# A change to a kernel

A Trainium2 kernel in raw Bass. Each change is traced through the code before it is run; then its result is given, and at the end why.

## The inputs

From the reference program:

~~~python
kernel_name = 'mk_adaln_d2_jaxref_r8_d7e0b1'
~~~

The reference program's inputs, by name, type and shape:

~~~text
L0_attn_x: float32 [1, 2048, 128]
L0_attn_W_q: float32 [128, 128]
L0_attn_W_dkv: float32 [128, 32]
L0_attn_W_uk: float32 [32, 128]
L0_attn_W_uv: float32 [32, 128]
L0_attn_W_o: float32 [128, 128]
L0_attn_ln_gamma: float32 [32]
L0_attn_ln_beta: float32 [32]
L0_ffn_Wr: float32 [8, 128]
L0_ffn_W1: float32 [8, 128, 512]
L0_ffn_W2: float32 [8, 512, 128]
L0_c: float32 [1, 128]
L0_wmod: float32 [128, 768]
L1_attn_Wq: float32 [16, 8, 8]
L1_attn_Wk: float32 [16, 8, 8]
L1_attn_Wv: float32 [16, 8, 8]
L1_attn_Wo: float32 [128, 128]
L1_ffn_gate_w: float32 [8, 128]
L1_ffn_expert_gate: float32 [8, 352, 128]
L1_ffn_expert_up: float32 [8, 352, 128]
L1_ffn_expert_down: float32 [8, 128, 352]
L1_ffn_shared_gate: float32 [352, 128]
L1_ffn_shared_up: float32 [352, 128]
L1_ffn_shared_down: float32 [128, 352]
L1_c: float32 [1, 128]
L1_wmod: float32 [128, 768]
~~~

## The kernel

This version passes the check below. Parts that the changes do not touch are left out, as marked.

~~~python
import numpy as np
import concourse.bass as bass
from concourse import mybir
from concourse.alu_op_type import AluOpType as ALU
from contextlib import ExitStack
F32 = mybir.dt.float32
BF = mybir.dt.bfloat16
U32 = mybir.dt.uint32
I32 = mybir.dt.int32
ACT = mybir.ActivationFunctionType
AX = mybir.AxisListType
P = 128
T = 2048
D = 128
H, HD = 16, 8
TILES = T // P
CH = 512
NC4 = T // CH
TPC = CH // P
# ... lines 20 to 24 left out
SCALE = float(1 / np.sqrt(np.float32(HD)))
GH = 4
NG = H // GH
RT = P // GH
ONE = HD
MXBUF = 3
PB = 3
ROWS0 = 2 * T
RTILES1 = 2 * T // P + E8 - 1
# ... lines 34 to 36 left out
PACK = [("consts", C_W), ("wq0", D), ("wdkv", LAT), ("wo0", D), ("wo1", D), ("wr0", E8), ("wr1", E8), ("w1small", 3 * HD)]
W_PACK = sum(w for _, w in PACK)
W_MOD = 2 + 12 * D
UNITS = [(g, Q) for Q in (1, 0, 2, 3) for g in range(NG - 1)] + [(NG - 1, Q) for Q in (3, 2, 1, 0)]
# ... lines 41 to 44 left out
def max_tiles(g, Q):
    return [(g, Q, j, qb, c) for qb in range(TPC) for c in range(Q + 1) for j in range(GH)]
def max_width(m):
    return CH if m[4] < m[1] else (m[3] + 1) * P
def step_off(s):
    return max(0, STEPS[s][2] * P - STEPS[s][1] * CH)
def on_diagonal(s):
    return STEPS[s][2] >= TPC * STEPS[s][1]
def schedule():
    maxes = [(u, m) for u, (g, Q) in enumerate(UNITS) for m in max_tiles(g, Q)]
    last_max = [max(k for k, (x, _) in enumerate(maxes) if x == u) for u in range(NU)]
    lat = .15
    pe = dve = act = 0.
    rows = [0.] * GH
# ... lines 59 to 66 left out
    while k < len(maxes) or s < NST or a < NST or chores:
# ... lines 68 to 93 left out
        elif what == "scores":
            off = step_off(s)
            pe = max(t + .1, pe) + .06
            rows[2 * half] = rows[2 * half + 1] = done = pe + (CH - off) / 1200
            if on_diagonal(s):
                pe = done = max(rows) + .2
                rows = [done] * GH
            act = max(act, done + lat) + .05 + 2 * (CH - off) * .000833
# ... lines 102 to 108 left out
        elif what == "values":
            pe = max(t, pe)
            rows = [pe + (CH - step_off(a)) / 1200 + .05] * GH
# ... lines 112 to 120 left out
        else:
# ... lines 122 to 124 left out
            rows = [pe] * GH
# ... lines 126 to 134 left out
            else:
                dve = max(dve, pe + lat) + {"norm": .55, "out": 2.5}[kind]
                free[b] = dve
                if kind == "norm":
                    normed[UNITS[x][1]] += 1
                    if normed[UNITS[x][1]] == NG:
# ... lines 141 to 145 left out
AT = {x: k for k, x in enumerate(ROT)}
USES = [len(range(b, NROT, MXBUF)) for b in range(MXBUF)]
TURN_NO = {x: n for n, x in enumerate(x for kind, x in ROT if kind == "turn")}
class Count:
    def __init__(self, sem):
        self.sem, self.value = sem, 0
# ... lines 152 to 154 left out
def setup(nc, m, dram):
    with ExitStack() as ctx:
# ... lines 157 to 164 left out
        with nc.Block() as block:
            @block.sync
            def _(sp):
# ... lines 168 to 172 left out
                for dst, key in ((m.cosT, "cos"), (m.sinT, "sin")):
                    sp.dma_start(dst[:], bass.AP(dram[key].tensor, 0, [[0, 2 * H], [T, HD // 2], [1, T]])).then_inc(m.sem("tables"), 16)
# ... lines 175 to 180 left out
            def _(pe):
                pe.wait_ge(bc_done, 2)
                for l in range(2):
                    for i, part in enumerate((0, 1, 3, 4)):
                        mm = pe.matmul(m.bank[0][:, 4 * l + i:4 * l + i + 1], wmod(l, part), scol[:, l:l + 1], start=True, stop=True)
                mm.then_inc(cols_ready, 1)
                for l in range(2):
                    for i, part in enumerate((2, 5)):
# ... lines 189 to 191 left out
            def _(g):
                g.memset(m.KT[:], 1.).then_inc(pool_set, 1)
                g.memset(m.VS[:], 0.).then_inc(pool_set, 1)
                g.wait_ge(pool_set, 2)
                g.memset(m.VS[:, :, :, HD:HD + 1], 1.).then_inc(pool_set, 1)
            @block.vector
            def _(v):
# ... lines 199 to 202 left out
                for src, dst in ((m.wq, m.wqr), (m.wuk, m.wukr)):
                    a = src.rearrange("p (h u d) -> p h u d", u=2, d=HD // 2)
                    b = dst[:].rearrange("p (h u d) -> p h u d", u=2, d=HD // 2)
                    v.tensor_scalar(b[:, :, 0], a[:, :, 1], -1., None, ALU.mult).then_inc(weights_ready, 1)
                    v.tensor_copy(b[:, :, 1], a[:, :, 0]).then_inc(weights_ready, 1)
                for i in range(3):
                    v.tensor_tensor(m.w1bd[:, i].rearrange("p (h e) -> p h e", e=HD),
                                    m.consts[:, C_BD:C_BD + P].rearrange("p (h e) -> p h e", e=HD),
                                    m.w1small[:, i:i + 1, :].to_broadcast([P, H, HD]), ALU.mult).then_inc(weights_ready, 1)
                v.tensor_copy(m.identb[:], m.consts[:, C_ID:C_ID + P]).then_inc(weights_ready, 1)
                v.tensor_copy(m.maskTb[:], m.consts[:, C_MT:C_MT + P]).then_inc(weights_ready, 1)
                v.memset(m.maskN[:, 0:CH - P], 0.).then_inc(weights_ready, 1)
                v.tensor_copy(m.maskN[:, CH - P:], m.consts[:, C_MN:C_MN + P]).then_inc(weights_ready, 1)
# ... lines 216 to 222 left out
                v.tensor_scalar(s2, m.bank[1][:], 0., 2., ALU.is_ge, ALU.mult).then_inc(gates.sem, 1)
                v.wait_ge(gates.sem, gates.next(5))
                v.tensor_scalar(s2, s2, -1., None, ALU.add).then_inc(gates.sem, 1)
                v.wait_ge(gates.sem, gates.next())
                v.tensor_tensor(g2, m.bank[1][:], s2, ALU.mult).then_inc(gates.sem, 1)
                v.wait_ge(gates.sem, gates.next())
                v.tensor_scalar(g2, g2, .25, None, ALU.max).then_inc(gates.sem, 1)
                v.wait_ge(gates.sem, gates.next())
                v.tensor_tensor(m.gates[:].rearrange("p a d -> p (a d)"), g2, s2, ALU.mult).then_inc(gates.sem, 1)
                v.wait_ge(gates.sem, gates.next())
                for l in range(2):
                    v.tensor_tensor(m.wo[l], m.wo[l], m.gates[:, 2 * l], ALU.mult).then_inc(weights_ready, 1)
def reciprocal_root(v, act_done, count, a, root, y, t):
    v.wait_ge(act_done[0], act_done[1])
    v.reciprocal(y, root).then_inc(count.sem, 1)
    v.wait_ge(count.sem, count.next())
    v.tensor_tensor(t, y, y, ALU.mult).then_inc(count.sem, 1)
    v.wait_ge(count.sem, count.next())
    v.tensor_tensor(t, t, a, ALU.mult).then_inc(count.sem, 1)
    v.wait_ge(count.sem, count.next())
    v.tensor_scalar(t, t, -.5, 1.5, ALU.mult, ALU.add).then_inc(count.sem, 1)
    v.wait_ge(count.sem, count.next())
    v.tensor_tensor(y, y, t, ALU.mult).then_inc(count.sem, 1)
    v.wait_ge(count.sem, count.next())
class LayerNorm:
    def __init__(self, nc, ctx, m, n, xn):
        self.xn, self.taken = xn, 0
        self.roots = (0, NC4, NC4 + 1, 2 * NC4 + 1)[n]
        sb = lambda name, s: ctx.enter_context(nc.sbuf_tensor(f"{name}_ln{n}", s, F32))
        self.m, self.base = m, n * NC4
        self.st, self.mv = sb("st", [P, TILES, 6]), sb("mv", [P, TILES, 2])
        self.a, self.root, self.y, self.t = (sb(k, [P, TILES]) for k in "a root y t".split())
        self.chain, self.var_ready, self.root_done, self.xn_ready = m.ln_chain, m.sem("ln_var"), m.sem("ln_root"), m.sem("ln_xn")
    def stats(self, v, c):
        m, k = self.m, self.chain
        for b in range(c * TPC, (c + 1) * TPC):
            v.bn_stats(self.st[:, b], m.x[:, b]).then_inc(k.sem, 1)
        v.wait_ge(k.sem, k.next(TPC))
        for b in range(c * TPC, (c + 1) * TPC):
            v.bn_aggr(self.mv[:, b], self.st[:, b]).then_inc(k.sem, 1)
        v.wait_ge(k.sem, k.next(TPC))
        v.tensor_scalar(self.a[:, c * TPC:(c + 1) * TPC], self.mv[:, c * TPC:(c + 1) * TPC, 1], EPS, None, ALU.add).then_inc(self.var_ready, 1)
        self.taken += 1
        v.wait_ge(self.var_ready, self.base + self.taken)
    def take_root(self, act, c=None):
        n, cs = (NC4, slice(0, TILES)) if c is None else (c + 1, slice(c * TPC, (c + 1) * TPC))
        act.wait_ge(self.var_ready, self.base + n)
        act.activation(self.root[:, cs], self.a[:, cs], ACT.Sqrt).then_inc(self.root_done, 1)
    def invert(self, v, c=None):
        cs = slice(0, TILES) if c is None else slice(c * TPC, (c + 1) * TPC)
        self.roots += 1
        reciprocal_root(v, (self.root_done, self.roots), self.chain, self.a[:, cs], self.root[:, cs], self.y[:, cs], self.t[:, cs])
    def normalise(self, v, c):
        m = self.m
        for b in range(c * TPC, (c + 1) * TPC):
            v.tensor_scalar(self.xn[:, b], m.x[:, b], self.mv[:, b, 0:1], self.y[:, b:b + 1], ALU.subtract, ALU.mult).then_inc(self.xn_ready, 1)
    def wait_chunk(self, pe, c):
        pe.wait_ge(self.xn_ready, TPC * (self.base + c + 1))
def project(nc, m, L, dram):
    with ExitStack() as ctx:
        sb = lambda name, s, d=F32: ctx.enter_context(nc.sbuf_tensor(f"{name}_pj{L}", s, d))
        hT = sb("hT", [P, T])
        qf = [sb(f"qf{i}", [P, T]) for i in range(2)]
        xn = sb("xn", [P, TILES, D])
        ln = LayerNorm(nc, ctx, m, 2 * L, xn)
        if L == 0:
            tmp = [sb(f"tmp{i}", [P, CH]) for i in range(2)]
            cen, sq, latn = (sb(k, [P, TILES, LAT]) for k in ("cen", "sq", "latn"))
            latT = sb("latT", [LAT, T])
            mean, a, root, y, t = (sb(k, [P, TILES]) for k in ("mean", "a", "root", "y", "t"))
            steps = [(i, c) for i in range(2) for c in range(NC4)]
        else:
            got = sb("got", [P, TILES, 2, D])
            steps = [(i, c) for c in range(NC4) for i in range(2)]
        names = "turned ht_ready lat_ready lat_var lat_root latn_ready latT_turned latT_ready v_ready v_out proj_ready proj_used".split()
# ... lines 298 to 304 stand in the diff
        s8, s4 = NS * L, NC4 * L
        product = (lambda n: (bank[5], bank[7])[n % 2]) if L == 0 else (lambda n: bank[4 + n % 4])
        rotated = lambda n: (bank[6], bank[0])[n % 2]
        v_bank = lambda c: bank[1 + c] if L == 0 else bank[c]
        ident = m.consts[:, C_ID:C_ID + P]
        cols = lambda c: slice(c * CH, (c + 1) * CH)
        with nc.Block() as block:
            @block.sync
            def _(sp):
                if L == 1:
# ... lines 315 to 335 stand in the diff
                    i, c = steps[n]
                    rhs = (latT if i and L == 0 else hT)[:, cols(c)]
                    if L == 0:
                        if n >= 2:
                            pe.wait_ge(proj_used, n - 1)
                        pe.matmul(rotated(n), (m.wqr, m.wukr)[i][:], rhs, start=True, stop=True)
                        mm = pe.matmul(product(n), (m.wq, m.wuk)[i], rhs, start=True, stop=True)
                    else:
                        if n >= 4:
                            pe.wait_ge(flat_ready[i], s4 + c - 1)
                        mm = pe.matmul(product(n), m.w1bd[:, i], rhs, start=True, stop=True)
                    mm.then_inc(proj_ready, 1)
                def values(c):
                    for t4 in range(TPC):
                        b = c * TPC + t4
                        mm = pe.matmul(v_bank(c)[:, t4 * P:(t4 + 1) * P], (latT if L == 0 else hT)[:, b * P:(b + 1) * P],
                                       m.wuv if L == 0 else m.w1bd[:, 2], start=True, stop=True)
                    mm.then_inc(v_ready, 1)
                for c in range(NC4):
                    ln.wait_chunk(pe, c)
                    for t4 in range(TPC):
                        mm = pe.transpose(bank[c][:, t4 * P:(t4 + 1) * P], xn[:, c * TPC + t4], ident)
                    mm.then_inc(turned, 1)
                    pe.wait_ge(ht_ready, s4 + c + 1)
                    if L == 0:
                        for b in range(c * TPC, (c + 1) * TPC):
                            mm = pe.matmul(bank[4][:, b * LAT:(b + 1) * LAT], hT[:, b * P:(b + 1) * P], m.wdkv, start=True, stop=True)
                        mm.then_inc(lat_ready, 1)
                    else:
                        heads(2 * c)
                        heads(2 * c + 1)
                        values(c)
                if L == 0:
                    heads(0)
                    heads(1)
                    pe.wait_ge(latn_ready, 1)
                    for c in range(NC4):
                        for t4 in range(TPC):
                            mm = pe.transpose(bank[1 + c][0:LAT, t4 * P:(t4 + 1) * P], latn[:, c * TPC + t4], ident)
                        mm.then_inc(latT_turned, 1)
                    for c in range(NC4):
                        pe.wait_ge(latT_ready, c + 1)
                        values(c)
                    for n in range(2, NS):
                        heads(n)
            @block.scalar
            def _(act):
                def flat_q(c):
                    act.wait_ge(proj_ready, s8 + 2 * c + 1)
                    act.copy(qf[0][:, cols(c)], product(2 * c)).then_inc(flat_ready[0], 1)
                def v_rows(c):
                    act.wait_ge(v_ready, s4 + c + 1)
                    act.copy(m.VS[:, c * TPC:(c + 1) * TPC, :, 0:HD],
                             v_bank(c).rearrange("p (b h d) -> p b h d", h=H, d=HD)).then_inc(v_out, 1)
                ln.take_root(act, 0)
                for c in range(NC4):
                    if c + 1 < NC4:
                        ln.take_root(act, c + 1)
                    act.wait_ge(turned, s4 + c + 1)
                    act.activation(hT[:, cols(c)], bank[c], ACT.Identity, bias=m.modc[:, 4 * L:4 * L + 1],
                                   scale=m.modc[:, 4 * L + 1:4 * L + 2]).then_inc(ht_ready, 1)
                    if L == 1:
                        flat_q(c)
                        v_rows(c)
                if L == 0:
                    act.wait_ge(lat_var, 1)
                    act.activation(root[:], a[:], ACT.Sqrt).then_inc(lat_root, 1)
                    for c in range(NC4):
                        act.wait_ge(latT_turned, c + 1)
                        act.activation(latT[:, cols(c)], bank[1 + c][0:LAT], ACT.Identity, bias=m.lngb[:, 1:2],
                                       scale=m.lngb[:, 0:1]).then_inc(latT_ready, 1)
                    act.wait_ge(m.sem("pool_set"), 3)
                    for c in range(NC4):
                        v_rows(c)
            @block.vector
            def _(v):
                def rope(n):
                    i, c = steps[n]
                    if n:
                        v.wait_ge(flat_ready[steps[n - 1][0]], steps[n - 1][1] + 1)
                    v.wait_ge(proj_ready, n + 1)
                    v.tensor_tensor(tmp[0][:], product(n), m.cosT[:, cols(c)], ALU.mult).then_inc(chain.sem, 1)
                    v.tensor_tensor(tmp[1][:], rotated(n), m.sinT[:, cols(c)], ALU.mult).then_inc(proj_used, 1)
                    v.wait_ge(chain.sem, chain.next())
                    v.wait_ge(proj_used, n + 1)
                    v.tensor_tensor(qf[i][:, cols(c)], tmp[0][:], tmp[1][:], ALU.add).then_inc(flat_ready[i], 1)
                def flat_k(c):
                    v.wait_ge(proj_ready, s8 + 2 * c + 2)
                    v.tensor_copy(qf[1][:, cols(c)], product(2 * c + 1)).then_inc(flat_ready[1], 1)
# ... lines 425 to 429 left out
                if L == 0:
# ... lines 431 to 445 left out
                    v.tensor_reduce(a[:], sq[:], AX.X, ALU.add).then_inc(chain.sem, 1)
                    v.wait_ge(chain.sem, chain.next())
                    v.tensor_scalar(a[:], a[:], 1 / LAT, EPS, ALU.mult, ALU.add).then_inc(lat_var, 1)
                    v.wait_ge(lat_var, 1)
                    reciprocal_root(v, (lat_root, 1), chain, a[:], root[:], y[:], t[:])
                    v.tensor_tensor(latn[:], cen[:], y[:].unsqueeze(2).to_broadcast([P, TILES, LAT]), ALU.mult).then_inc(latn_ready, 1)
                    v.wait_ge(m.sem("tables"), 32)
                    for n in range(NS):
                        rope(n)
                else:
                    for c in range(NC4):
                        ln.invert(v, c)
                        ln.normalise(v, c)
                        if c:
                            flat_k(c - 1)
                        if c + 1 < NC4:
                            chunk_in(c + 1)
                    flat_k(NC4 - 1)
def load_rows(sp, m, L, dram, got):
    for c in range(NC4):
        sp.dma_start(got[:, c * TPC:(c + 1) * TPC].rearrange("p b i d -> p b (i d)"),
                     dram[f"eo{L}"][0:2 * T].rearrange("(b p i) d -> p b (i d)", p=P, i=2)[:, c * TPC:(c + 1) * TPC]).then_inc(m.sem(f"rows_back{c}"), 16)
def add_rows(v, m, L, c, got):
    added = m.sem("cb_added")
    v.wait_ge(m.sem(f"rows_back{c}"), 16 * (L + 1))
    for i in range(2):
        xs = m.x[:, c * TPC:(c + 1) * TPC]
        v.tensor_tensor(xs, xs, got[:, c * TPC:(c + 1) * TPC, i], ALU.add).then_inc(added, 1)
        v.wait_ge(added, 2 * (L * NC4 + c) + i + 1)
def attention(nc, m, L, dram, weight_loads, ln):
    with ExitStack() as ctx:
        sb = lambda name, s, d=F32: ctx.enter_context(nc.sbuf_tensor(f"{name}_at{L}", s, d))
        QT, KT, VS = m.QT, m.KT, m.VS
        probs = sb("probs", [P, PB, GH, CH])
        avs = sb("avs", [P, 2, CH])
        mxp = sb("mxp", [P, 2, TPC * GH, NC4])
        mx = sb("mx", [P, 2, TPC * GH])
        shrow = sb("shrow", [GH, 2, CH])
        junk = sb("junk", [P, MXBUF, CH])
        att, attT, rec = sb("att", [P, TILES, H, HD]), sb("attT", [P, CH]), sb("rec", [P, 2, TPC, GH])
        st, mxb, avb = m.st, m.mxb, m.avb
        s_ = m.sem
        weights_in, heads_in = s_("weights_in"), [s_(f"heads_in{c}") for c in range(NC4)]
        st_ready = [s_(f"st_ready{i}") for i in range(2)]
        exp_done = [s_(f"exp_done{i}") for i in range(2)]
        shift_set = [s_(f"shift_set{i}") for i in range(2)]
        mx_free = [s_(f"mx_free{b}") for b in range(MXBUF)]
        av_done, av_free, max_final, mx_ready, shift_row, rec_ready = (s_(n) for n in (
            "av_done", "av_free", "max_final", "mx_ready", "shift_row", "rec_ready"))
        RB, SB, UB = L * NROT, L * NST, L * NU
        row = lambda j, n: slice(RT * j, RT * j + n)
        def released(k):
            return mx_free[k % MXBUF], L * USES[k % MXBUF] + k // MXBUF + 1
        with nc.Block() as block:
            @block.sync
            def _(sp):
                loads = list(weight_loads)
                for n, u in enumerate(x for kind, x in ROT if kind == "turn"):
                    g, Q = UNITS[u]
                    sp.wait_ge(shift_row, UB + n + 1)
                    sp.dma_start(QT[ONE:P:RT, g, Q * CH:(Q + 1) * CH], shrow[:, n % 2]).then_inc(shift_set[n % 2], 16)
                    if n > 1:
                        for dst, src in loads[:2]:
                            sp.dma_start(dst, src).then_inc(weights_in, 16)
                        del loads[:2]
                sp.wait_ge(weights_in, 16 * m.weights_total)
            @block.tensor
            def _(pe):
                def rotate(k):
                    kind, x = ROT[k]
                    buf = mxb[k % MXBUF]
                    if L or k >= MXBUF:
                        pe.wait_ge(mx_free[k % MXBUF], L * USES[k % MXBUF] + k // MXBUF)
                    if kind == "max":
                        g, Q, j, qb, c = x
# ... lines 521 to 527 stand in the diff
                        pe.wait_ge(max_final, UB + x + 1)
                        for qb in range(TPC):
                            mm = pe.transpose(buf[0:GH, qb * P:(qb + 1) * P], mx[:, x % 2, qb * GH:(qb + 1) * GH], m.consts[:, C_ID:C_ID + P])
                        mm.then_inc(mx_ready, 1)
                    elif kind == "norm":
                        pe.wait_ge(av_free, UB + x + 1)
                        for qb in range(TPC):
                            mm = pe.transpose(buf[:, qb * P:(qb + 1) * P], avs[:, x % 2, qb * P:(qb + 1) * P], m.consts[:, C_ID:C_ID + P])
                        mm.then_inc(mx_ready, 1)
                    elif kind == "attT":
                        for g in range(NG):
                            pe.wait_ge(*released(AT["norm", UNITS.index((g, x))]))
                        for qb in range(TPC):
                            mm = pe.transpose(buf[:, qb * P:(qb + 1) * P], att[:, x * TPC + qb].rearrange("p h d -> p (h d)"),
                                              m.consts[:, C_ID:C_ID + P])
                        mm.then_inc(mx_ready, 1)
                    else:
                        pe.wait_ge(*released(AT["attT", x]))
                        for qb in range(TPC):
                            mm = pe.matmul(buf[:, qb * P:(qb + 1) * P], attT[:, qb * P:(qb + 1) * P], m.wo[L], start=True, stop=True)
                        mm.then_inc(mx_ready, 1)
                def scores(s, half):
                    g, Q, kb = STEPS[s]
                    off = step_off(s)
                    if kb == 0 and half == 0:
                        n = TURN_NO[UNIT[s]]
                        pe.wait_ge(shift_set[n % 2], 16 * (L * NU // 2 + n // 2 + 1))
                    if SB + s:
                        pe.wait_ge(exp_done[half], SB + s)
                    for y in range(2):
                        j = 2 * half + y
                        mm = pe.matmul(st[half][:, y, off:CH], KT[row(j, HD + 1), g, kb * P:(kb + 1) * P],
                                       QT[row(j, HD + 1), g, Q * CH + off:(Q + 1) * CH], start=True, stop=True, tile_position=(RT * j, 0),
                                       skip_group_check=on_diagonal(s))
                    if on_diagonal(s):
                        for y in range(2):
                            mm = pe.matmul(st[half][:, y, off:off + P], m.identb[:], m.maskTb[:], start=False, stop=True, skip_group_check=True)
                    mm.then_inc(st_ready[half], 1)
                def values(s):
                    g, Q, kb = STEPS[s]
                    off = step_off(s)
                    if kb == 0 and UB + UNIT[s]:
                        pe.wait_ge(av_free, UB + UNIT[s])
                    for half in range(2):
                        pe.wait_ge(exp_done[half], SB + s + 1)
                    for j in range(GH):
                        mm = pe.matmul(avb[row(j, RT), off:CH], VS[:, kb, GH * g + j, :], probs[:, s % PB, j, off:CH],
                                       start=kb == 0, stop=kb == TPC * Q + 3, tile_position=(0, RT * j), skip_group_check=True)
                    mm.then_inc(av_done, 1)
                for item in PE_ORDER:
                    if item[0] == "rot":
                        rotate(item[1])
                    elif item[0] == "values":
                        values(item[1])
                    else:
                        scores(item[1], item[2])
            @block.scalar
            def _(act):
                def exponent(s, half):
                    off = step_off(s)
                    if half == 0 and SB + s >= PB:
                        act.wait_ge(av_done, SB + s - PB + 1)
                    act.wait_ge(st_ready[half], SB + s + 1)
                    act.activation(probs[:, s % PB, 2 * half:2 * half + 2, off:CH], st[half][:, :, off:CH], ACT.Exp,
                                   scale=SCALE).then_inc(exp_done[half], 1)
                def evacuate(u):
                    act.wait_ge(av_done, SB + FIRST[u + 1])
                    if u >= 2:
                        act.wait_ge(mx_ready, RB + AT["norm", u - 2] + 1)
                    act.copy(avs[:, u % 2, :], avb[:]).then_inc(av_free, 1)
                def turned(k):
                    kind, x = ROT[k]
                    buf, free = mxb[k % MXBUF], mx_free[k % MXBUF]
                    act.wait_ge(mx_ready, RB + k + 1)
                    if kind == "attT":
                        act.copy(attT[:], buf[:]).then_inc(free, 1)
                    else:
# ... lines 605 to 607 left out
                        act.copy(shrow[:, n % 2], buf[0:GH, :]).then_inc(shift_row, 1)
# ... lines 609 to 618 left out
            def _(v):
                for k, (kind, x) in enumerate(ROT):
# ... lines 621 to 624 left out
                    if kind == "max":
                        g, Q, j, qb, c = x
                        u, w = UNITS.index((g, Q)), max_width(x)
                        dst = mxp[:, u % 2, qb * GH + j, c:c + 1]
                        if c < Q:
                            ins = v.tensor_reduce(dst, buf[:, 0:w], AX.X, ALU.max)
                        else:
                            ins = v.tensor_tensor_reduce(junk[:, k % MXBUF, 0:w], buf[:, 0:w], m.maskN[:, CH - w:], 1.0, -3e38,
                                                         ALU.add, ALU.max, dst)
                        ins.then_inc(free, 1)
                        if (qb, c, j) == (TPC - 1, Q, GH - 1):
                            for y in range(MXBUF):
                                last = max(i for i, r in enumerate(ROT[:k + 1]) if i % MXBUF == y and r[0] == "max")
                                v.wait_ge(*released(last))
                            v.tensor_reduce(mx[:, u % 2, :], mxp[:, u % 2, :, 0:Q + 1], AX.X, ALU.max, negate=True).then_inc(max_final, 1)
                    elif kind == "norm":
                        g, Q = UNITS[x]
                        sums = buf[:].rearrange("p (q j c) -> p q j c", j=GH, c=32)
                        v.reciprocal(rec[:, x % 2], sums[:, :, :, HD]).then_inc(rec_ready, 1)
                        v.wait_ge(rec_ready, UB + x + 1)
                        v.tensor_tensor(att[:, TPC * Q:TPC * Q + TPC, GH * g:GH * g + GH], sums[:, :, :, 0:HD],
                                        rec[:, x % 2].unsqueeze(3).to_broadcast([P, TPC, GH, HD]), ALU.mult).then_inc(free, 1)
# ... lines 647 to 651 left out
def route(nc, m, L, dram, ln):
    with ExitStack() as ctx:
# ... lines 654 to 669 left out
        s4 = L * NC4
# ... lines 671 to 674 left out
        with nc.Block() as block:
            @block.tensor
            def _(pe):
# ... lines 678 to 683 left out
                for c in range(NC4):
                    if c + 1 < NC4:
                        turn(c + 1)
                    pe.wait_ge(ht_ready, s4 + c + 1)
# ... lines 688 to 694 left out
            def _(act):
                ln.take_root(act)
                for c in range(NC4):
                    act.wait_ge(turned, s4 + c + 1)
                    act.activation(hT[:, c * CH:(c + 1) * CH], m.bank[c][:], ACT.Identity, bias=m.modc[:, 4 * L + 2:4 * L + 3],
# ... lines 700 to 709 left out
            def _(v):
# ... lines 711 to 798 left out
                for i, oh in enumerate((oh1, oh2)):
# ... lines 800 to 809 left out
def scatter_rows(g, m, L, dram):
    pos_ready, scattered = m.sem("rt_pos"), m.sem("rt_scattered")
    for i in range(2):
# ... lines 813 to 815 left out
        for b in range(TILES):
            g.indirect_dma_start(out=dram[f"perm{L}"], out_offset=bass.IndirectOffsetOnAxis(ap=m.pos[:, i, b:b + 1], axis=0),
                                 in_=m.rows[:, i, b], in_offset=None).then_inc(scattered, 16)
    g.wait_ge(scattered, (L + 1) * 32 * 16)
def experts0(nc, m, dram, w1, w2):
    with ExitStack() as ctx:
# ... lines 822 to 824 left out
        hT = [sb(f"hTf{i}", [P, CH]) for i in range(2)]
        hid = [sb(f"hid{i}", [P, TPC, CH]) for i in range(2)]
        eo = [sb(f"eo{i}", [P, TPC, D]) for i in range(2)]
        loaded, slot_ready, stored = [m.sem(f"f0_loaded{i}") for i in range(4)], m.sem("f0_slot"), [m.sem(f"f0_stored{i}") for i in range(2)]
# ... lines 829 to 832 left out
        with nc.Block() as block:
# ... lines 834 to 841 left out
            def _(g):
                for e in range(E8):
                    g.wait_ge(loaded[e % 4], 16 * (e // 4 + 1))
                    if e >= 2:
                        g.wait_ge(stored[e % 2], 16 * TPC * (e // 2))
                    g.tensor_copy(slot[e % 2][:], rows[e % 4][:, :, D]).then_inc(slot_ready, 1)
                    g.wait_ge(slot_ready, e + 1)
                    for t4 in range(TPC):
                        g.wait_ge(eo_ready, e * TPC + t4 + 1)
                        g.indirect_dma_start(out=dram["eo0"], out_offset=bass.IndirectOffsetOnAxis(ap=slot[e % 2][:, t4:t4 + 1], axis=0),
                                             in_=eo[e % 2][:, t4], in_offset=None).then_inc(stored[e % 2], 16)
                for i in range(2):
                    g.wait_ge(stored[i], 16 * TPC * E8 // 2)
# ... lines 855 to 894 left out
            def _(v):
                for e in range(E8):
                    if e >= 2:
                        v.wait_ge(stored[e % 2], 16 * TPC * (e // 2))
# ... lines 899 to 903 left out
def shared_expert(nc, m, dram, gw, uw, dw):
    with ExitStack() as ctx:
        sb = lambda name, s, d=F32: ctx.enter_context(nc.sbuf_tensor(f"{name}_sh", s, d))
        sg = [sb(f"sg{i}", [P, CH]) for i in range(2)]
        hid = [sb(f"hid{i}", [P, 3, CH]) for i in range(2)]
        tmp = [sb(f"tmp{i}", [P, TPC, D]) for i in range(2)]
        gu_ready, silu_done, hid_ready, down_ready, tmp_ready, x_done = (m.sem("sh_" + n) for n in "gu silu hid down tmp x".split())
        bank, S = m.bank, E8
        with nc.Block() as block:
# ... lines 913 to 916 left out
            def _(pe):
                def down(c):
# ... lines 919 to 921 left out
                    for t4 in range(TPC):
                        for f, (o, w) in enumerate(BLOCKS1):
# ... lines 924 to 926 left out
                for c in range(NC4):
                    for f, (o, w) in enumerate(BLOCKS1):
# ... lines 929 to 931 left out
                        for z, wt in enumerate((gw, uw)):
                            mm = pe.matmul(bank[2 * (n % 2) + z][0:w], wt[:, S, o:o + w], m.hT[:, c * CH:(c + 1) * CH], start=True, stop=True)
# ... lines 934 to 946 left out
            def _(v):
# ... lines 948 to 955 left out
                for n in range(3 * NC4):
                    c, f = divmod(n, 3)
# ... lines 958 to 965 left out
def experts1(nc, m, dram, gw, uw, dw):
    with ExitStack() as ctx:
# ... lines 968 to 976 left out
        loaded, stored = [m.sem(f"f1_loaded{i}") for i in range(4)], [m.sem(f"f1_stored{i}") for i in range(4)]
# ... lines 978 to 982 left out
        with nc.Block() as block:
            @block.sync
            def _(sp):
                def load(n, z, q):
                    sp.dma_start(rows[z][:], dram["perm1"][bass.ds(n * P, P)]).then_inc(loaded[z], 16)
                for n in range(4):
                    load(n, n, 0)
                for n in range(4):
# ... lines 991 to 993 left out
                    load(n + 4, n, 1)
                with sp.Fori(1, Q4 - 2) as i:
                    for z in range(4):
# ... lines 997 to 999 left out
                        load(4 * i + 4 + z, z, i + 1)
                for n in range(4 * Q4 - 8, N - 4):
# ... lines 1002 to 1004 left out
                    load(n + 4, n % 4, n // 4 + 1)
            @block.gpsimd
            def _(g):
                def meta(z, q, reused=True):
                    if reused:
                        g.wait_ge(stored[z], 16 * q)
# ... lines 1011 to 1014 left out
                def store(n, z):
                    g.wait_ge(slot_ready, n + 1)
                    g.wait_ge(eo_ready, n + 1)
                    g.sem_inc(passed, 1)
                    g.indirect_dma_start(out=dram["eo1"], out_offset=bass.IndirectOffsetOnAxis(ap=slot[z][:, 0:1], axis=0),
                                         in_=eo[z][:], in_offset=None).then_inc(stored[z], 16)
                for z in range(2):
                    meta(z, 0, False)
                for n in range(4):
# ... lines 1024 to 1027 left out
                    store(n, n)
                with g.Fori(1, Q4 - 1) as i:
                    for z in range(4):
                        meta((z + 2) % 4, i + (z + 2) // 4)
                        store(4 * i + z, z)
                for n in range(4 * Q4 - 4, N):
                    if n + 2 < N:
                        meta((n + 2) % 4, (n + 2) // 4)
                    store(n, n % 4)
                for z in range(4):
                    g.wait_ge(stored[z], 16 * (Q4 - (z >= N % 4)))
            @block.tensor
            def _(pe):
                expert = lambda n: pe.value_load(m.tile_expert[0:1, bass.ds(n, 1)], min_val=0, max_val=E8 - 1)
# ... lines 1042 to 1044 left out
                def gate_up(n, z):
                    e = expert(n)
                    pe.wait_ge(ht_ready, n + 1)
                    pe.matmul(G[z % 2][:, 0:FF1], hT[z % 2][:], gw[:, bass.ds(e, 1), :], start=True, stop=True)
                    pe.matmul(U[z % 2][:, 0:FF1], hT[z % 2][:], uw[:, bass.ds(e, 1), :], start=True, stop=True).then_inc(gu_ready, 1)
                def turn_hidden(n, z, later=True):
# ... lines 1051 to 1053 left out
                    for f, (o, w) in enumerate(BLOCKS1):
                        mm = pe.transpose(X[z % 2][0:w, (f + 1) * P:(f + 2) * P], hid[z % 2][:, o:o + w], ident)
                    mm.then_inc(hid_turned, 1)
                def down(n, z, reused=True):
# ... lines 1058 to 1061 left out
                    for f, (o, w) in enumerate(BLOCKS1):
                        mm = pe.matmul(O[z % 2][:, 0:P], hidT[z % 2][0:w, f], dw[0:w, bass.ds(e, 1), f], start=f == 0, stop=f == 2)
# ... lines 1064 to 1111 left out
            def _(v):
# ... lines 1113 to 1116 left out
                    v.wait_ge(hid_turned, n + 1)
                    v.tensor_copy(hidT[z % 2][:], X[z % 2][:, P:4 * P].rearrange("p (f t) -> p f t", t=P)).then_inc(hidT_ready, 1)
                def finish(n, z, q, reused=True):
                    if reused:
                        v.wait_ge(stored[z % 4], 16 * q)
                    v.wait_ge(down_ready, n + 1)
                    v.wait_ge(weight_ready, n + 1)
                    v.scalar_tensor_tensor(eo[z % 4][:], O[z % 2][:, 0:P], weight[z % 4][:, 0:1], m.gates[:, 3], ALU.mult, ALU.mult).then_inc(eo_ready, 1)
                hidden(0, 0)
                for n in range(1, 6):
                    hidden(n, n)
                    hidden_turned(n - 1, n - 1)
                    if n >= 2:
                        finish(n - 2, n - 2, 0, False)
                with v.Fori(1, Q4 - 1) as i:
                    for z in range(2, 6):
                        hidden(4 * i + z, z)
                        hidden_turned(4 * i + z - 1, z - 1)
                        finish(4 * i + z - 2, z - 2, i)
                for n in range(4 * Q4 - 2, N):
                    hidden(n, n)
                    hidden_turned(n - 1, n - 1)
                    finish(n - 2, n - 2, (n - 2) // 4)
                hidden_turned(N - 1, N - 1)
                finish(N - 2, N - 2, (N - 2) // 4)
                finish(N - 1, N - 1, (N - 1) // 4)
def combine(nc, m, dram, out):
    with ExitStack() as ctx:
        got = ctx.enter_context(nc.sbuf_tensor("got_cb", [P, TILES, 2, D], F32))
        added, written = m.sem("cb_added"), m.sem("cb_written")
        with nc.Block() as block:
            @block.vector
            def _(v):
                for c in range(NC4):
                    add_rows(v, m, 1, c, got)
            @block.sync
            def _(sp):
                load_rows(sp, m, 1, dram, got)
                for c in range(NC4):
                    sp.wait_ge(added, (NC4 + c + 1) * 2)
                    sp.dma_start(out[0].rearrange("(b p) d -> p b d", p=P)[:, c * TPC:(c + 1) * TPC], m.x[:, c * TPC:(c + 1) * TPC]).then_inc(written, 16)
                sp.wait_ge(written, 16 * NC4)
class Memory:
    def __init__(self, nc, ctx):
        sb = lambda n, s, d=F32: ctx.enter_context(nc.sbuf_tensor(n, s, d))
        self.sems = {}
        self.new_sem = lambda n: ctx.enter_context(nc.semaphore(n))
        self.x = sb("x", [P, TILES, D])
        self.QT, self.KT = sb("qt", [P, NG, T]), sb("kt", [P, NG, T])
        self.VS = sb("vs", [P, TILES, H, 32])
        self.pack, self.lpack = sb("pack_sb", [P, W_PACK]), sb("lpack_sb", [LAT, 2 * D + 2])
        at = {}
        o = 0
        for name, w in PACK:
            at[name], o = self.pack[:, o:o + w], o + w
        self.consts, self.wq, self.wdkv = at["consts"], at["wq0"], at["wdkv"]
        self.wo, self.wr = [at["wo0"], at["wo1"]], [at["wr0"], at["wr1"]]
        self.w1small = at["w1small"].rearrange("p (i e) -> p i e", e=HD)
        self.wuk, self.wuv, self.lngb = self.lpack[:, 0:D], self.lpack[:, D:2 * D], self.lpack[:, 2 * D:2 * D + 2]
        self.identb, self.maskTb, self.maskN = sb("identb", [P, P], BF), sb("maskTb", [P, P], BF), sb("maskN", [P, CH])
        self.wqr, self.wukr, self.w1bd = sb("wqr", [P, D]), sb("wukr", [LAT, D]), sb("w1bd", [P, 3, D])
        self.modc, self.gates = sb("modc", [P, 8]), sb("gates", [P, 4, D])
        self.pos = sb("pos", [P, 2, TILES], U32)
        self.tile_expert = sb("tile_expert", [P, 40], I32)
        self.st = [ctx.enter_context(nc.psum_tensor(f"st{i}", [P, 2, CH], F32)) for i in range(2)]
        self.mxb = [ctx.enter_context(nc.psum_tensor(f"mx{i}", [P, CH], F32)) for i in range(MXBUF)]
        self.avb = ctx.enter_context(nc.psum_tensor("av", [P, CH], F32))
        self.bank = [self.st[0][:, 0], self.st[0][:, 1], self.st[1][:, 0], self.st[1][:, 1]] + [b[:] for b in self.mxb] + [self.avb[:]]
        self.ln_chain, self.pj_chain, self.rt_chain = (Count(self.sem(n)) for n in ("ln_chain", "pj_chain", "rt_chain"))
        self.weights_total = 0
    def sem(self, name):
        if name not in self.sems:
            self.sems[name] = self.new_sem(name)
        return self.sems[name]
def adaln_two_layers(nc, *aps):
# ... lines 1192 to 1199 stand in the diff
        m = Memory(nc, ctx)
        with ExitStack() as tables:
            m.cosT, m.sinT = (tables.enter_context(nc.sbuf_tensor(n, [P, T], F32)) for n in ("cosT", "sinT"))
            setup(nc, m, dram)
            project(nc, m, 0, dram)
        for L in range(2):
            if L:
                project(nc, m, 1, dram)
            with ExitStack() as wctx:
                sb = lambda n, s: wctx.enter_context(nc.sbuf_tensor(n, s, F32))
                if L == 0:
                    w1, w2 = sb("w1_sb", [P, E8, FF0]), sb("w2_sb", [P, E8 * FF0 // P, D])
                    weight_loads = [(w1[:, e], dram["w1"][e]) for e in range(E8)] + [
                        (w2[:, 4 * e:4 * e + 4], dram["w2"][e].rearrange("(k p) d -> p k d", p=P)) for e in range(E8)] + [
                        (dram["perm1"].rearrange("(p r) d -> p (r d)", p=P), dram["pad"].rearrange("(p r) d -> p (r d)", p=P))]
                else:
                    gw, uw, dw = sb("gw_sb", [P, E8 + 1, FF1]), sb("uw_sb", [P, E8 + 1, FF1]), sb("dw_sb", [P, E8 + 1, 3, D])
                    weight_loads = [(dst[:, 3 * z:3 * z + 3], dram[key][:, 3 * z:3 * z + 3])
                                    for z in range(3) for dst, key in ((gw, "gw"), (uw, "uw"), (dw, "dw"))]
                m.weights_total += len(weight_loads)
                ln = LayerNorm(nc, wctx, m, 2 * L + 1, None)
                attention(nc, m, L, dram, weight_loads, ln)
                m.hT = wctx.enter_context(nc.sbuf_tensor(f"hT{L}", [P, T], F32))
                m.rows = wctx.enter_context(nc.sbuf_tensor(f"rows{L}", [P, 2, TILES, ROW], F32))
                route(nc, m, L, dram, ln)
                if L == 0:
                    experts0(nc, m, dram, w1, w2)
                else:
                    shared_expert(nc, m, dram, gw, uw, dw)
                    experts1(nc, m, dram, gw, uw, dw)
        combine(nc, m, dram, out)
INPUTS = ["x", "mod", "pack", "lpack", "cos", "sin", "pad", "w1", "w2", "gw", "uw", "dw"]
def layout(i):
    a = {k: np.asarray(v) for k, v in i.items()}
    q = np.arange(P)
    consts = np.zeros((P, C_W), np.float32)
    consts[:, C_ID:C_ID + P] = np.eye(P)
    consts[:, C_MN:C_MN + P] = np.where(q[None, :] <= q[:, None], 0, NEG)
    consts[:, C_MT:C_MT + P] = np.where(q[:, None] <= q[None, :], 0, NEG)
    consts[:, C_UP:C_UP + P] = q[:, None] < q[None, :]
    consts[:, C_BD:C_BD + P] = q[:, None] // HD == q[None, :] // HD
    consts[:, C_I8:C_I8 + E8] = np.arange(E8) - E8
    consts[:, C_IT:C_IT + 40] = np.arange(40)
    consts[:, C_TH:C_TH + TILES] = P * np.arange(TILES)
    consts[:, C_SL:C_SL + 2 * TILES] = (2 * (P * np.arange(TILES)[None, None, :] + q[:, None, None]) + np.arange(2)[None, :, None]).reshape(P, -1)
    pad = np.zeros((ROWS1, ROW), np.float32)
    pad[:, D] = 2 * T + np.arange(ROWS1)
    half = HD // 2
    inv = (np.float32(1.0) / np.float32(10000.0) ** (np.arange(half, dtype=np.float32) / np.float32(half))).astype(np.float32)
    ang = (np.arange(T, dtype=np.float32)[None, :] * inv[:, None]).astype(np.float32)
    dw = np.zeros((E8 + 1, 3 * P, D), np.float32)
    dw[:E8, :FF1] = a["L1_ffn_expert_down"].transpose(0, 2, 1)
    dw[E8, :FF1] = a["L1_ffn_shared_down"].T
    both = lambda e, s: np.concatenate([a[e], a[s][None]]).transpose(2, 0, 1)
    heads = [a[f"L1_attn_{n}"].reshape(P, HD) for n in ("Wq", "Wk", "Wv")]
    return {
        "x": a["L0_attn_x"][0], "cos": np.cos(ang).astype(np.float32), "sin": np.sin(ang).astype(np.float32),
        "pad": pad,
        "mod": np.concatenate([a["L0_c"].T, a["L1_c"].T, a["L0_wmod"], a["L1_wmod"]], 1),
        "pack": np.concatenate([consts, a["L0_attn_W_q"], a["L0_attn_W_dkv"], a["L0_attn_W_o"], a["L1_attn_Wo"],
                                a["L0_ffn_Wr"].T, a["L1_ffn_gate_w"].T] + heads, 1),
        "lpack": np.concatenate([a["L0_attn_W_uk"], a["L0_attn_W_uv"], a["L0_attn_ln_gamma"][:, None], a["L0_attn_ln_beta"][:, None]], 1),
        "w1": a["L0_ffn_W1"], "w2": a["L0_ffn_W2"],
        "gw": both("L1_ffn_expert_gate", "L1_ffn_shared_gate"), "uw": both("L1_ffn_expert_up", "L1_ffn_shared_up"),
        "dw": dw.reshape(E8 + 1, 3, P, D).transpose(2, 0, 1, 3)}
def kernel(**inputs):
    import concourse.bacc as bacc
    from concourse.bass_utils import run_bass_kernel_spmd
    nc = bacc.Bacc("TRN2", target_bir_lowering=False, num_devices=1)
    arrays, args = {}, []
    laid = layout(inputs)
    for name in INPUTS:
        a = np.ascontiguousarray(laid[name])
        arrays[f"in_{name}_dram"] = a
        args.append(nc.dram_tensor(f"in_{name}_dram", a.shape, mybir.dt.from_np(a.dtype), kind="ExternalInput").ap())
    args.append(nc.dram_tensor("out_0_dram", (1, T, D), F32, kind="ExternalOutput").ap())
# ... lines 1276 to 1278 left out
~~~

## The check

Each version is built for the chip and then run in the instruction-level simulator with its race detector on. The run must end, and the outputs must be finite and agree with the reference within bounds. A version can fail by a data race, a semaphore race, a deadlock, NaN or inf, wrong values, a read of memory that it has not written, or a refusal by the build. The simulator fills memory that was never written with NaN and refuses most reads of bytes that still belong to an earlier tile. The race detector takes semaphore waits and drains, with what follows from them, as order. Queue order serves between TensorE's matmuls and transposes, except in the row-tile case below; on another engine it does not order a compute instruction's write after an earlier compute instruction's read, whatever the distance. It also counts as data races, when nothing orders them, two engines on one PSUM bank and 32-partition quadrant, reads included; two matmuls from different row tiles of one tiling mode into one bank and quadrant; and two Pool instructions in which different Q7 cores both read or both write the same 16 partitions, the cores being counted from each operand's start partition. A wait on an engine's compute instruction covers its earlier compute instructions. Most reads of SBUF or PSUM bytes last written under another tensor's name are refused, padding included.

## Change 1, to the kernel above

~~~diff
--- before.py
+++ after.py
@@ -298,7 +298,6 @@
         (turned, ht_ready, lat_ready, lat_var, lat_root, latn_ready, latT_turned, latT_ready, v_ready, v_out, proj_ready,
          proj_used) = (m.sem("pj_" + k) for k in names)
         flat_ready = [m.sem(f"pj_flat{i}") for i in range(2)]
-        stored = [m.sem(f"pj_stored{i}") for i in range(2)]
         chain = m.pj_chain
         bank = m.bank
         NS = len(steps)
@@ -315,21 +314,11 @@
                     load_rows(sp, m, 0, dram, got)
                 else:
                     sp.wait_ge(m.sem("pool_set"), 3)
-                def store(n):
-                    i, c = steps[n]
+                for n, (i, c) in enumerate(steps):
                     sp.wait_ge(flat_ready[i], s4 + c + 1)
-                    sp.dma_start(dram[f"{'qk'[i]}{L}"][:, cols(c)], qf[i][:, cols(c)]).then_inc(stored[n % 2], 16)
-                def load(n):
-                    i, c = steps[n]
-                    sp.wait_ge(stored[n % 2], 16 * (s4 + n // 2 + 1))
-                    for j in range(GH):
-                        sp.dma_start((m.QT, m.KT)[i][RT * j:RT * j + HD, :, cols(c)], bass.AP(
-                            dram[f"{'qk'[i]}{L}"].tensor, j * HD * T + c * CH, [[T, HD], [GH * HD * T, NG], [1, CH]])).then_inc(m.sem(f"heads_in{c}"), 16)
-                store(0)
-                for n in range(1, NS):
-                    store(n)
-                    load(n - 1)
-                load(NS - 1)
+                    for h in range(H):
+                        g, j = divmod(h, GH)
+                        sp.dma_start((m.QT, m.KT)[i][RT * j:RT * j + HD, g, cols(c)], qf[i][h * HD:(h + 1) * HD, cols(c)]).then_inc(m.sem(f"heads_in{c}"), 16)
             @block.tensor
             def _(pe):
                 def heads(n):
@@ -521,7 +510,7 @@
                         w = max_width(x)
                         if (qb, c, j) == (0, 0, 0):
                             for z in range(Q + 1):
-                                pe.wait_ge(heads_in[z], 16 * 2 * GH * (L + 1))
+                                pe.wait_ge(heads_in[z], 16 * 2 * H * (L + 1))
                         pe.matmul(buf[:, 0:w], QT[row(j, HD), g, (4 * Q + qb) * P:(4 * Q + qb + 1) * P], KT[row(j, HD), g, c * CH:c * CH + w],
                                   start=True, stop=True, tile_position=(RT * j, 0)).then_inc(mx_ready, 1)
                     elif kind == "turn":
@@ -1192,8 +1181,6 @@
     dram = dict(zip(INPUTS, aps))
     out = aps[-1]
     for L in range(2):
-        for key in ("q", "k"):
-            dram[f"{key}{L}"] = nc.dram_tensor(f"{key}_heads{L}", [H * HD, T], F32).ap()
         dram[f"perm{L}"] = nc.dram_tensor(f"perm{L}", [(ROWS0, ROWS1)[L], ROW], F32).ap()
         dram[f"eo{L}"] = nc.dram_tensor(f"eo{L}", [2 * T + (0, ROWS1)[L], D], F32).ap()
     with ExitStack() as ctx:
~~~

### Trace

1. The diff, hunk by hunk.
 - `project` names: the semaphores `pj_stored0` and `pj_stored1` go.
 - `project` sync block: `store`/`load` through DRAM `q{L}`/`k{L}` become, per step, one wait on `flat_ready[i]` and 16 SBUF to SBUF copies from `qf[i]` into `m.QT`/`m.KT`, each adding 16 to `heads_in{c}`.
 - `attention` `rotate`: the `heads_in[z]` threshold goes from `16 * 2 * GH * (L + 1)` to `16 * 2 * H * (L + 1)`.
 - `adaln_two_layers`: the DRAM tensors `q_heads*` and `k_heads*` go.

2. Is the row mapping kept? The old source was offset `j*HD*T + c*CH` with steps `[T, HD]`, `[GH*HD*T, NG]`, so head (g, j) came from rows (4g+j)*8 to +7. The new code has `g, j = divmod(h, GH)`, so h = 4g+j, and reads `qf[i][h*HD:(h+1)*HD, cols(c)]`. For h = 0 rows 0-7 go to partitions 0-7, g 0. For h = 6 (g 1, j 2) rows 48-55 go to partitions 64-71, g 1. For h = 15 rows 120-127 go to partitions 96-103, g 3. Both sides are 8 partitions by 512 fp32, and partitions come from dim 0 on each side. The mapping is right, and partition 8 of each row tile (`ONE`) stays untouched.

3. Counts. Each chunk c gets 16 copies for i = 0 and 16 for i = 1, so 32*16 = 512 per layer; the wait is 16*2*16 = 512 at L = 0 and 1024 at L = 1. Because each wait asks for the entire total, no partial sum of several copies can meet it. The printed wait `(L + 1) * 32 * 16` on `rt_scattered` already reaches 1024, so the value is not new.

4. Producer before copy. At L = 0 steps run (0,0)..(0,3),(1,0)..(1,3); the copy at n = 5 (i 1, c 1) waits for `flat_ready[1]` at 2, which `rope(5)` increments with its write of `qf[1][:, cols(1)]`. At L = 1, n = 0 waits for `flat_ready[0]` at 5, from `flat_q(0)`; n = 7 waits for `flat_ready[1]` at 8, from `flat_k(3)`. The read after write is covered. `KT` and its memset: `sp.wait_ge(m.sem("pool_set"), 3)` stays ahead of the L = 0 copies.

5. Waits that left with the removed block. `sp.wait_ge(stored[n % 2], ...)` in `load(n)` was run for all eight n, and so all DRAM stores, the only DMA readers of `qf`, had finished before the sync body ended. The late loads could still fly past the block, but they read DRAM and wrote the lasting `QT`/`KT`. The new copies read `qf` themselves, and the sync body ends after issuing the last of them with no wait on their completion.

6. Does `qf` outlive those copies? It comes from `sb(f"qf{i}", [P, T])`, inside `with ExitStack() as ctx` in `project`, and is released when `project` returns. Question: what waits for `heads_in` afterwards? Only PE in `rotate`: at the first max of a unit, `for z in range(Q + 1)`. `UNITS` starts with Q = 1, so the first units wait for `heads_in[0]` and `heads_in[1]` only. Copies of chunks 2 and 3 are waited for first by a Q = 2 or Q = 3 unit.

7. Which new tensor takes those bytes? At L = 0, counted above the lasting tensors and assuming stack placement: cosT and sinT 0-16 KiB, hT 16-24, qf0 24-32, qf1 32-40. Afterwards: `range(3)` loads of `3*z` cover E8+1 = 9 entries, so E8 is 8; `w2[:, 4*e:4*e+4]` gives FF0 = 512. w1 is 8*512*4 = 16 KiB (0-16), w2 is 32*128*4 = 16 KiB (16-32), `ln` is 384+128+4*64 = 768 bytes, and then `probs` [P, 3, 4, 512] starts at 32.75 KiB. Slot 0 spans 32.75-40.75 KiB. Chunk 2 of qf1 is 36-38 KiB and chunk 3 is 38-40 KiB, both inside slot 0.

8. Who writes slot 0 first? `exponent(0, 0)` writes `probs[:, 0, 0:2]` (32.75-36.75) and `exponent(0, 1)` writes j 2 and 3 (36.75-40.75). The steps begin with a unit of Q = 1 as the units do. ACT waits `st_ready[half]`, from PE scores, which follow `shift_set` at 16 and the maxes behind `heads_in[0]` and `heads_in[1]`. Nothing there names `heads_in[2]` or `heads_in[3]`.

9. Could the `shift_set` DMA order it, being issued from SP after the copies? The Trainium skill's page on DMA says completion is not FIFO per issuing engine: a DMA with few engines says nothing about an earlier one on more. The shift copy covers 4 partitions, so at most k = 4, while the head copies have 8 partitions and k = 8. Engines 4 to 7 are not covered. The block's end is a meeting of engines; the printed code ends blocks with explicit DMA waits, such as `sp.wait_ge(weights_in, ...)`, where completion matters. Whether the block's end drains outstanding DMAs is not shown, and nothing printed supports it.

10. Layer 1. With hT 0-8, qf0 8-16, qf1 16-24 KiB, the freed bytes go to `gw`, `uw` and what follows. The weight loads are issued from the third turn on, behind the same partial waits, so a similar exposure exists there; FF1 is in left-out lines and the exact overlap is not computed.

11. Remaining places. The removed DRAM names appear in no other printed line. DMA operands at partitions such as 48 are legal, and 2 KiB runs keep descriptor counts small. No wait loses its increments, so no hang follows.

12. Weighing. Mapping, counts and producers hold. The fault is a write after read: the copies of `qf1` chunks 2 and 3 are still unordered when ScalarE writes `probs` slot 0 in the first attention unit. In simulated time the copies may well finish early, so values would likely stay right, but the race detector asks for order and finds none. The forecast is a data race in layer 0 attention; the residual doubt is the block's end and the exact placement.

Verdict before the run: it fails with a data race (chance of passing: 14 in 100).

### Result

The version failed with a data race.

~~~text
RaceCondition: Single-core race (core 0)
WRITE(probs_at0) without proper synchronization with prior op READ(qf1_pj0) that updates heads_in2 to 272, but this WRITE only waited on heads_in2 >= 0. The prior op is SDMA packets on HWDGE queue of SP (qSPDynamicHW) engines 0,1,2,3,4,5,6,7 (#105 on engine 0).
Prior Instruction I-247 :  SP DMACopy wait:S[pj_flat1]>=3 out=[dt.float32@kt_set+1024:[[8192, 8], [1, 512]]] in=[dt.float32@qf1_pj0_set+1024:[[2048, 8], [1, 512]]] queue=qSPDynamicHW mode=Copy oob_is_err=True cce_op=AluOpType.bypass single_packet=False ant_dge_precooked=False  update:S[heads_in2]+=16
Current Instruction I-4460 : ACT Activation wait:S[st_ready0]>=1 out=[dt.float32@probs_at0_set:[[6144, 128], [1, 1024]]] in=[dt.float32@st0_set:[[1024, 128], [1, 1024]], 0, 0.3535533845424652, 0] func=ActivationFunctionType.Exp  update:S[exp_done0]++1
~~~

## Trying a fix

Steps 5 to 8 found it. I-247 is the h = 0 copy of `qf1` chunk 2 (`pj_flat1` >= 3; 16 earlier copies plus it give 272). I-4460 is `exponent(0, 0)`, writing `probs_at0` slot 0 with no wait on `heads_in2`. The sync body must outlast its copies.

~~~diff
--- before.py
+++ after.py
@@ -320,4 +320,6 @@
                         g, j = divmod(h, GH)
                         sp.dma_start((m.QT, m.KT)[i][RT * j:RT * j + HD, g, cols(c)], qf[i][h * HD:(h + 1) * HD, cols(c)]).then_inc(m.sem(f"heads_in{c}"), 16)
+                for c in range(NC4):
+                    sp.wait_ge(m.sem(f"heads_in{c}"), 16 * 2 * H * (L + 1))
             @block.tensor
             def _(pe):
~~~

SP now ends its body only after all 32 copies of every chunk, and the block's end should carry that order to ScalarE and to the weight loads of both layers. The totals are 512 and 1024 per semaphore, equal to PE's waits and to the increments issued, so nothing hangs. No space is added. The remaining doubts are that the block's end may not carry the order, and a second fault behind the first. Chance of passing: 90 in 100.

The patched version passed the check.

The pass confirms that the block's end carries SP's waits to ScalarE and that the totals 512 and 1024 are reached; the patched version was not run on a chip. It cures the fault: the direct copies stay, and `qf` now outlives them. It gives up the overlap of late chunk 2 and 3 copies with the first Q = 1 unit of `attention`. The `heads_in[z]` waits in `rotate` now look redundant; no run removed them. The sentence that the sync body must outlast its copies is stricter than the rule: waits placed after the block, but ahead of every new write to those bytes, would order them too; no run tried that.

## Why change 1 failed

The rule comes from the message and the check: a read by an SP DMA must be ordered by a wait before a compute engine rewrites the bytes. Before the change, the `stored` waits in `load(n)` covered each DMA that read `qf`, and the copies still in flight at the block's end read DRAM.

On a chip, the DMA page gives the completion semaphore as the ordering, so a late copy could read probabilities as K values. Likely the copies finish long before; whether they ever run that late is not run.

The trace in hindsight. Steps 5 to 8 decided it. The result settles the doubt that step 9 left open: the block's end did not order these copies for the checker. Step 7's addresses assumed stack placement; the message confirms the overlap, not the offsets. Step 9's "at most k = 4" and k = 8 follow the DMA page, and the message shows engines 0 to 7 for the head copy.

Step 10 said "a similar exposure exists there" for layer 1 while it left the exact overlap uncomputed; no run shows it. The added loop is in `project` for both layers, so the patched version has those waits too.

To carry over. When DMAs start reading a scoped SBUF buffer directly, check that waits order all of them before anything writes those bytes again under a new tensor; a consumer that waits only for the completion of earlier copies does not protect the bytes that later copies read.
